# A change to a kernel

A Trainium2 kernel in raw Bass. Each change is traced through the code before it is run; then its result is given, and at the end why.

## The inputs

From the reference program:

~~~python
kernel_name = 'mk_vit_tower_d1_tok_img1024_r4_26cbeb'
~~~

The reference program's inputs, by name, type and shape:

~~~text
x: float32 [32, 3, 112, 112]
L0_tok_W: float32 [256, 768]
L0_tok_b: float32 [256]
L0_attn_w_attn: float32 [256, 768]
L0_attn_w_proj: float32 [256, 256]
L0_attn_lambda_q1: float32 [8]
L0_attn_lambda_q2: float32 [8]
L0_attn_lambda_k1: float32 [8]
L0_attn_lambda_k2: float32 [8]
L0_attn_gamma: float32 [16]
L0_ffn_Wg: float32 [16, 256]
L0_ffn_We_gate: float32 [16, 128, 256]
L0_ffn_We_up: float32 [16, 128, 256]
L0_ffn_We_down: float32 [16, 256, 128]
L0_ffn_Ws_gate: float32 [512, 256]
L0_ffn_Ws_up: float32 [512, 256]
L0_ffn_Ws_down: float32 [256, 512]
L0_ffn_Wsg: float32 [1, 256]
~~~

## The kernel

This version passes the check below. Parts that the changes do not touch are left out, as marked.

~~~python
from contextlib import ExitStack
import concourse.bass as bass
from concourse import mybir
F32 = mybir.dt.float32
F32R = mybir.dt.float32r
BF16 = mybir.dt.bfloat16
I32 = mybir.dt.int32
U32 = mybir.dt.uint32
ALU = mybir.AluOpType
ACT = mybir.ActivationFunctionType
AX = mybir.AxisListType
IMAGES, S, D, PIX = 32, 49, 256, 768
TOK = IMAGES * S
TT = 2 * S
NT = TOK // TT
WTP = 3
KP = PIX // 128
KD = D // 128
HP = 8
VW = 34
SLOT = 64
PARTS = 6
QPART = (0, 0, 1, 1, 0, 2)
KPART = (0, 1, 0, 1, 2, 0)
CHUNK = 4 * S
NCHUNK = TOK // CHUNK
E, TOPK, HID, SH_HID = 16, 2, 128, 512
BLK = 128
NBLK = (TOK * TOPK + E * (BLK - 1)) // BLK
YR = 8
SH = 8 * S
NSH = TOK // SH
SH1 = 2
SB = SH_HID // 128
EGU = E * KD * 2 * HID
WE = EGU + E * D
SGU = SB * KD * 2 * HID
WSH = SGU + SB * D
STG = 1024
EPS = 1e-5
LAMBDA_INIT = 0.8 - 0.6
BIG = -1e30
C_ID = 0
C_UP = C_ID + 128
C_ONE = C_UP + 128
C_SEL = C_ONE + 128
C_MASK = C_SEL + 128
C_RESET = C_MASK + S
C_IOTA = C_RESET + E * NT
C_BLK = C_IOTA + E
C_END = C_BLK + NBLK
# ... lines 52 to 64 left out
def build(nc, xt, wt, tb, wa, wp, gam, lam, wg, we, wsh, cst, out):
    ctx = ExitStack()
    with ctx:
        V, A, T, G, SP = nc.vector, nc.scalar, nc.tensor, nc.gpsimd, nc.sync
        def sem(name):
            return ctx.enter_context(nc.semaphore(name))
        def bc(ap, shape):
            return ap.broadcast_to(shape)
        slots_x = nc.dram_tensor("slots_x", (NBLK * BLK, D), F32, kind="Internal").ap()
        slots_y = nc.dram_tensor("slots_y", (NBLK * BLK, D), F32, kind="Internal").ap()
        h2_dram = nc.dram_tensor("h2_dram", (TOK, D), F32, kind="Internal").ap()
        acc_dram = nc.dram_tensor("acc_dram", (TOK, D), F32, kind="Internal").ap()
        def keep(name, shape, dt=F32):
            return ctx.enter_context(nc.sbuf_tensor(name, shape, dt))
        cs = keep("cs", [128, C_END])
        ident = cs[:, C_ID:C_ID + 128]
        hn2 = keep("hn2", [TT, NT, D])
        hn2T_h = keep("hn2T_h", [128, KD, TOK], F32R)
        hn2T_l = keep("hn2T_l", [128, KD, TOK], F32R)
        logits = keep("logits", [TT, NT, E + 1])
# ... lines 85 to 92 left out
        def ea(name, shape, dt=F32):
            return early.enter_context(nc.sbuf_tensor(name, shape, dt))
# ... lines 95 to 98 left out
        wp_h = ea("wp_h", [128, 2, D], F32R)
        wp_l = ea("wp_l", [128, 2, D], F32R)
        wg_sb = ea("wg_sb", [128, KD, E + 1])
# ... lines 102 to 119 left out
        def fa(name, shape, dt=F32):
            return first.enter_context(nc.sbuf_tensor(name, shape, dt))
# ... lines 122 to 138 left out
        parts = ea("parts", [128, 4, 3, CHUNK], BF16)
        rest = [ea(f"rest{n}", [128, CHUNK]) for n in range(2)]
# ... lines 141 to 144 left out
        PT = [ea(f"PT{n}", [TT, 4, 128]) for n in range(2)]
        rz = ea("rz", [128, 8])
        on = ea("on", [128, 8, 16])
# ... lines 148 to 157 left out
        ao = ea("ao", [128, 2, HP, 16])
        aT_h = ea("aT_h", [128, 2, 2, S], F32R)
        aT_l = ea("aT_l", [128, 2, 2, S], F32R)
        h2 = [ea(f"h2{n}", [TT, D]) for n in range(2)]
        hn2w = [ea(f"hn2w{n}", [TT, D]) for n in range(2)]
        st2 = ea("st2", [TT, 6])
        mv2 = ea("mv2", [TT, 2])
        ve2 = ea("ve2", [TT, 1])
        ln2 = ea("ln2", [TT, 1])
        q0 = ea("q0", [TT, 1])
        q1 = ea("q1", [TT, 1])
        q2 = ea("q2", [TT, 1])
        q3 = ea("q3", [TT, 1])
        rs2 = ea("rs2", [TT, 1])
        h2T = ea("h2T", [128, KD, TT])
        early.close()
        def la(name, shape, dt=F32):
            return ctx.enter_context(nc.sbuf_tensor(name, shape, dt))
# ... lines 176 to 186 left out
        def ma(name, shape, dt=F32):
            return middle.enter_context(nc.sbuf_tensor(name, shape, dt))
# ... lines 189 to 224 left out
        bank = [ctx.enter_context(nc.psum_tensor(f"bank{n}", [128, 512], F32)) for n in range(8)]
# ... lines 226 to 243 left out
        qk_made, part0, rest1, part1, part2 = (sem(n) for n in ("qk_made", "part0", "rest1", "part1", "part2"))
# ... lines 245 to 252 left out
        ao_done, ao_turned, aT_hi, aT_lo, projected = (
            sem(n) for n in ("ao_done", "ao_turned", "aT_hi", "aT_lo", "projected"))
        h2_done, st2_done, mv2_done, ve2_done, ln2_done, q0_done = (
            sem(n) for n in ("h2_done", "st2_done", "mv2_done", "ve2_done", "ln2_done", "q0_done"))
        hn2_kept = sem("hn2_kept")
        newton2, hn2_done, hn2_turned, h2T_done, h2T_hi, h2T_lo = (
            sem(n) for n in ("newton2", "hn2_done", "hn2_turned", "h2T_done", "h2T_hi", "h2T_lo"))
        gated, logit_done = sem("gated"), sem("logit_done")
# ... lines 261 to 280 left out
        def need(eng, s, value):
            if isinstance(value, int) and value <= 0:
                return
            eng.wait_ge(s, value)
        NZ = NBLK * BLK // (128 * 5)
        assert NZ == NT // 2
        NW, NS = WE // STG, WSH // STG
        SPLITS = ((0, 1), (2,), (3, 4), (5,))
        assert NW == SH1 * 6
        def pipeline(eng, steps, count, mod, lead, lag, begin=None):
            def turn(b, q):
                if begin and q == 0:
                    begin(b)
                for ahead, step in steps:
                    if isinstance(b, int) and not 0 <= b + ahead < count:
                        continue
                    step(b + ahead, (q + ahead) % mod)
            for b in range(-lead, 4):
                turn(b, b % mod)
            with eng.Fori(4 // mod, count // mod - 1) as t:
                for q in range(mod):
                    turn(mod * t + q, q)
            for b in range(count - mod, count + lag):
                turn(b, b % mod)
        def embedding(eng, steps):
            pipeline(eng, steps, NT, 2, 1, 2)
        def blocks(eng, steps, begin=None):
            pipeline(eng, steps, NBLK, 4, 1, 2, begin)
        POSTS = {0: [("P", -2)], 1: [("N", -2)], 2: [("G", -2), ("R", -1)], 3: [("A", -1)],
                 4: [("P", -1)], 5: [("N", -1)], 6: [("G", -1), ("R", 0)], 7: [("A", 0)]}
        def attention(eng, steps, qk, post):
            def half(c, k, cc, last):
                for item in steps:
                    if item == "rest":
                        if k < 4 and not last:
                            qk(c + 1, k, 1 - cc)
                        for what, ahead in POSTS.get(k, ()):
                            tile = 2 * c + ahead
                            if not (isinstance(tile, int) and tile < 0):
                                post(what, tile, ahead % 2, c, k, last)
                        continue
                    lag, step = item
                    c_, k_, cc_ = (c, k - lag, cc) if k >= lag else (c - 1, k - lag + 8, 1 - cc)
                    if not (isinstance(c_, int) and c_ < 0) and k_ < 8:
                        step(c_, k_, cc_)
            def chunk(c, cc, last=False):
                for k in range(8):
                    half(c, k, cc, last)
            chunk(0, 0)
            chunk(1, 1)
            with eng.Fori(1, NCHUNK // 2 - 1) as s:
                chunk(2 * s, 0)
                chunk(2 * s + 1, 1)
            chunk(NCHUNK - 2, 0)
            chunk(NCHUNK - 1, 1, last=True)
            half(NCHUNK - 1, 8, 1, True)
            half(NCHUNK - 1, 9, 1, True)
            for what, tile in (("P", NT - 2), ("N", NT - 2), ("G", NT - 2), ("R", NT - 1), ("A", NT - 1),
                               ("P", NT - 1), ("N", NT - 1), ("G", NT - 1)):
                post(what, tile, tile % 2, NCHUNK - 1, 8, True)
        block = ctx.enter_context(nc.Block())
        @block.sync
        def _(sp):
            def row(value):
                return value if isinstance(value, int) else sp.snap(value)
            def load_x(i, b):
                r = row(i * 128)
                need(sp, x_lo, i - 1)
                need(sp, x_hi, i - 1)
                sp.dma_start(xr[b][:].rearrange("p k t -> p (k t)"), xt[bass.ds(r, 128), :]).then_inc(x_in[b], 16)
# ... lines 351 to 391 left out
            def chunk(c, cc, last=False):
                if not last:
                    stack(c + 1, 1 - cc)
                for p in range(2):
                    if not (isinstance(c, int) and c == 0):
                        store_h2(2 * c - 2 + p, p)
                    if not last:
                        load_vx(2 * p, c + 1)
                        load_vx(2 * p + 1, c + 1)
            def store_h2(pair, b):
                r = row(pair * TT)
                sp.wait_ge(h2_done, pair + 1)
                sp.dma_start(h2_dram[bass.ds(r, TT), :], h2[b][:]).then_inc(h2_out[b], 16)
# ... lines 405 to 411 left out
            store_h2(NT - 2, 0)
            store_h2(NT - 1, 1)
            sp.wait_ge(logit_done, NT)
            for b in range(2):
                sp.wait_ge(h2_out[b], 16 * NT // 2)
            def stage(n, b, weights, at):
                at = row(at)
                need(sp, w_lo, n - 2)
                sp.dma_start(stg[b][:], weights[:, bass.ds(at, STG)]).then_inc(stg_in[b], 16)
            def load_h2r(t, b):
                r = row(t * TT)
                need(sp, sh_acc, t - 1)
                sp.dma_start(h2r[b][:], h2_dram[bass.ds(r, TT), :]).then_inc(h2_in[b], 16)
            def store_acc(t, b):
                r = row(t * TT)
                sp.wait_ge(sh_acc, t + 1)
                sp.dma_start(acc_dram[bass.ds(r, TT), :], acc[b][:]).then_inc(acc_out[b], 16)
            def shared_tiles(c, last):
                for tt in range(4):
                    if not (last and tt >= 2):
                        load_h2r(4 * c + tt + 2, tt % 2)
                    store_acc(4 * c + tt, tt % 2)
# ... lines 434 to 443 left out
            def load_block(b, q):
                r = row(b * BLK)
                need(sp, b_turned, b - 3)
                sp.dma_start(bx[q][:], slots_x[bass.ds(r, BLK), :]).then_inc(bx_in[q], 16)
            def store_block(b, q):
                r = row(b * BLK)
                sp.wait_ge(b_ykept, b + 1)
                sp.dma_start(slots_y[bass.ds(r, BLK), :], by[q][:]).then_inc(by_out[q], 16)
# ... lines 452 to 464 left out
            def load_acc(t, par):
                sp.wait_ge(acc_out[par], 16 * (t // 2 + 1))
                need(sp, part_sum, t - 1)
                sp.dma_start(accr[par][:], acc_dram[t * TT:(t + 1) * TT, :]).then_inc(acc_in[par], 16)
            def store_out(t, par):
                sp.wait_ge(fin_done, t + 1)
                sp.dma_start(out[t * TT:(t + 1) * TT, :], fin[par][:]).then_inc(fin_out[par], 16)
# ... lines 472 to 485 left out
        def _(pool):
            def split_lo(i, b):
                pool.wait_ge(x_hi, i + 1)
                need(pool, embedded, i - 1)
                G.tensor_tensor(x_l[b][:], xr[b][:], x_h[b][:].bitcast(F32), ALU.subtract).then_inc(x_lo, 1)
            split_lo(0, 0)
            split_lo(1, 1)
            with pool.Fori(1, NT // 2) as t:
                split_lo(2 * t, 0)
                split_lo(2 * t + 1, 1)
            G.memset(zero[:], 0.0).then_inc(pool_init, 1)
            G.memset(three[:], 3.0).then_inc(pool_init, 1)
            G.memset(woff[:], 0).then_inc(pool_init, 1)
            G.memset(vst[:, :, :, 32:VW], 1.0).then_inc(pool_init, 1)
            for n in range(4):
                G.memset(vx[n][:], 0.0).then_inc(pool_init, 1)
            zx = slots_x.rearrange("(n p r) d -> n p (r d)", p=128, r=5)
            def norm_tile(tile, b):
                pool.wait_ge(att_done, 4 * tile + 4)
                need(pool, ms_done, tile)
                a = att[b][:].rearrange("p i h d -> p (i h) d")
                G.tensor_tensor(sq[:], a, a, ALU.mult).then_inc(sq_done, 1)
                pool.wait_ge(r0_done, tile + 1)
                G.tensor_tensor(nt1[:], r0[:], r0[:], ALU.mult).then_inc(newton, 1)
                pool.wait_ge(newton, 4 * tile + 1)
                G.tensor_tensor(nt2[:], nt1[:], ms2[:], ALU.mult).then_inc(newton, 1)
                pool.wait_ge(newton, 4 * tile + 2)
                G.tensor_tensor(nt3[:], three[:], nt2[:], ALU.subtract).then_inc(newton, 1)
                pool.wait_ge(newton, 4 * tile + 3)
                G.tensor_tensor(rr[:], r0[:], nt3[:], ALU.mult).then_inc(newton, 1)
                pool.wait_ge(newton, 4 * tile + 4)
                need(pool, ao_turned, tile)
                G.tensor_tensor(ao[:].rearrange("p i h d -> p (i h) d"), a,
                                bc(rr[:].unsqueeze(2), [128, 2 * HP, 16]), ALU.mult).then_inc(ao_done, 1)
            pool.wait_ge(pool_init, 8)
            with pool.Fori(0, NZ) as t:
                G.dma_start(zx[bass.ds(t, 1)].rearrange("a p n -> (a p) n"), zero[:]).then_inc(zeroed, 16)
                norm_tile(2 * t, 0)
                norm_tile(2 * t + 1, 1)
            pool.wait_ge(slots_known, 1)
            pool.wait_ge(zeroed, 16 * NZ)
            for k in range(TOPK):
                for i in range(NT):
                    G.indirect_dma_start(out=slots_x, out_offset=bass.IndirectOffsetOnAxis(ap=slot_u[:, k, i:i + 1], axis=0),
                                         in_=hn2[:, i, :], in_offset=None).then_inc(scattered, 16)
            for q in range(4):
                pool.wait_ge(by_out[q], 16 * NBLK // 4)
            for i in range(NT):
                if i >= YR:
                    pool.wait_ge(fin_done, i - YR + 1)
                for k in range(TOPK):
                    G.indirect_dma_start(out=hn2[:, TOPK * (i % YR) + k, :], out_offset=None, in_=slots_y,
                                         in_offset=bass.IndirectOffsetOnAxis(ap=slot_u[:, k, i:i + 1], axis=0)).then_inc(y_in[i % YR], 16)
        @block.scalar
        def _(act):
# ... lines 541 to 554 left out
            def split_wa(i, b):
                if isinstance(i, int) and i == 2:
                    act.wait_ge(wa_in, 16)
                    A.activation(wa_h[:], war[:], ACT.Copy).then_inc(wa_hi, 1)
            def guess(i, b):
# ... lines 560 to 562 left out
                need(act, h_newton, 3 * i - 3)
                A.activation(y1[b][:], ln1[b][:], ACT.Exp, scale=-0.5).then_inc(h_guess, 1)
            def keep_hT(i, b):
                act.wait_ge(hn_turned, i + 1)
                A.activation(hT_h[:, :, bass.ds(i * TT, TT)],
                             bank[4 + b][:, 0:KD * TT].rearrange("p (k t) -> p k t", k=KD), ACT.Copy).then_inc(hT_hi, 1)
            embedding(act, [(1, split_x), (0, guess), (-2, keep_hT), (0, split_wa)])
            act.wait_ge(lam_b, 1)
            A.activation(laml[:], lam2[:], ACT.Exp).then_inc(lam_c, 1)
            act.wait_ge(wp_g, 1)
            A.activation(wp_h[:], wpg[:], ACT.Copy).then_inc(wp_hi, 1)
            def qk(c, m, cc):
                act.wait_ge(qk_made, 4 * c + m + 1)
                need(act, stacked[1 - cc], 192 * (c + cc))
                A.activation(parts[:, m, 0, :], bank[6 + m % 2][:, 0:CHUNK], ACT.Copy,
                             scale=0.125 if m < 2 else 1.0).then_inc(part0, 1)
                act.wait_ge(rest1, 4 * c + m + 1)
                A.activation(parts[:, m, 1, :], rest[m % 2][:], ACT.Copy).then_inc(part1, 1)
            for m in range(4):
                qk(0, m, 0)
            act.wait_ge(pool_init, 8)
            for i in range(NT):
                act.wait_ge(v_made, i + 1)
                A.activation(vst[:, i, :, 0:32], bank[4 + i % 2][0:TT, 0:D].rearrange("p (h n) -> p h n", h=HP),
                             ACT.Copy).then_inc(v_kept, 1)
            def exp_half(c, k, cc):
                u, b = 8 * c + k, k % 2
                act.wait_ge(turned, u + 1)
                need(act, weighed, u - 1)
                A.activation(PT[b][:].rearrange("p a t -> p (a t)"), bank[2 + b][0:TT, :], ACT.Exp).then_inc(exped, 1)
            def post(what, tile, b, c, k, last):
                if what == "R":
                    act.wait_ge(ms2_done, tile + 1)
                    A.activation(lnr[:], ms2[:], ACT.Ln).then_inc(ln_done, 1)
                    act.wait_ge(ln_done, tile + 1)
                    need(act, newton, 4 * tile)
                    A.activation(r0[:], lnr[:], ACT.Exp, scale=-0.5).then_inc(r0_done, 1)
                elif what == "A":
                    act.wait_ge(ao_turned, tile + 1)
                    need(act, projected, tile)
                    A.activation(aT_h[:], bank[6][:, 0:256].rearrange("p (i j t) -> p j i t", i=2, j=2)[:, :, :, 0:S],
                                 ACT.Copy).then_inc(aT_hi, 1)
                elif what == "P":
                    act.wait_ge(ve2_done, tile + 1)
                    A.activation(ln2[:], ve2[:], ACT.Ln).then_inc(ln2_done, 1)
                    act.wait_ge(ln2_done, tile + 1)
                    need(act, newton2, 4 * tile)
                    A.activation(q0[:], ln2[:], ACT.Exp, scale=-0.5).then_inc(q0_done, 1)
                elif what == "N":
                    act.wait_ge(hn2_done, tile + 1)
                    A.activation(hn2[:, bass.ds(tile, 1), :].rearrange("p a n -> p (a n)"), hn2w[b][:], ACT.Copy).then_inc(hn2_kept, 1)
                    act.wait_ge(hn2_turned, tile + 1)
                    need(act, h2T_lo, tile)
                    need(act, gated, tile)
                    A.activation(h2T[:].rearrange("p k t -> p (k t)"), bank[6][:, 0:KD * TT], ACT.Copy).then_inc(h2T_done, 1)
            attention(act, [(1, exp_half), "rest"], qk=qk, post=post)
            act.wait_ge(gate_diff, 1)
            A.activation(ed[:], dl[:], ACT.Exp).then_inc(e_exp, 1)
            A.activation(ez[:], logits[:, :, E], ACT.Exp, scale=-1.0).then_inc(e_exp, 1)
            def split_hi(n, b, dst):
                act.wait_ge(stg_in[b], 16 * ((n - b) // 3 + 1) if isinstance(n, int) else 16 * (n + 1))
                A.activation(dst, stg[b][:], ACT.Copy).then_inc(w_hi, 1)
            for n in range(NS):
                split_hi(n, n, wsh_h[:, n * STG:(n + 1) * STG])
# ... lines 627 to 640 left out
            def block_hi(b, q):
                par = q % 2
                act.wait_ge(b_turned, b + 1)
                need(act, b_gu, b - 1)
                A.activation(bxT_h[par][:].rearrange("p k t -> p (k t)"), bank[par][:, 0:D], ACT.Copy).then_inc(b_hi, 1)
            def block_silu(b, q):
                par = q % 2
                act.wait_ge(b_gu, b + 1)
                need(act, b_h, b - 1)
                A.activation(bsg[par][:], bank[2 + par][:, 0:HID], ACT.Silu).then_inc(b_silu, 1)
            def block_hhi(b, q):
                par = q % 2
                act.wait_ge(b_hturned, b + 1)
                need(act, b_y, b - 1)
                A.activation(bhT_h[par][:], bank[4 + par][:, 0:BLK], ACT.Copy).then_inc(b_hhi, 1)
            def block_keep(b, q):
                act.wait_ge(b_y, b + 1)
                need(act, by_out[q], 4 * b - 4 * q)
                A.activation(by[q][:], bank[6 + q % 2][:, 0:D], ACT.Copy).then_inc(b_ykept, 1)
# ... lines 660 to 663 left out
        def _(dve):
# ... lines 665 to 670 left out
            def h_of(i):
                return h[:, bass.ds(i, 1), :].rearrange("p a n -> p (a n)")
            def embed_out(i, b):
                dve.wait_ge(embedded, i + 1)
                V.tensor_tensor(h_of(i), bank[6 + b][0:TT, 0:D], bias[:], ALU.add).then_inc(h_done, 1)
            def stats(i, b):
                dve.wait_ge(small_in, 64)
                dve.wait_ge(h_done, i + 1)
                V.bn_stats(st1[b][:], h_of(i)).then_inc(h_stats, 1)
            def aggregate(i, b):
                dve.wait_ge(small_in, 64)
                dve.wait_ge(h_stats, i + 1)
                V.bn_aggr(mv1[b][:], st1[b][:]).then_inc(h_aggr, 1)
            def variance(i, b):
                dve.wait_ge(h_aggr, i + 1)
                V.tensor_scalar(ve1[b][:], mv1[b][:, 1:2], EPS, None, ALU.add).then_inc(h_var, 1)
            def newton_a(i, b):
                dve.wait_ge(h_guess, i + 1)
                V.scalar_tensor_tensor(yx1[b][:], y1[b][:], ve1[b][:], y1[b][:], ALU.mult, ALU.mult).then_inc(h_newton, 1)
            def newton_b(i, b):
                dve.wait_ge(h_newton, 3 * i + 1)
                V.tensor_scalar(yn1[b][:], yx1[b][:], -0.5, 1.5, ALU.mult, ALU.add).then_inc(h_newton, 1)
            def newton_c(i, b):
                dve.wait_ge(h_newton, 3 * i + 2)
                V.tensor_tensor(rs1[b][:], y1[b][:], yn1[b][:], ALU.mult).then_inc(h_newton, 1)
            def norm(i, b):
                dve.wait_ge(h_newton, 3 * i + 3)
                need(dve, hn_turned, i - 1)
                V.tensor_scalar(hn[b][:], h_of(i), mv1[b][:, 0:1], rs1[b][:], ALU.subtract, ALU.mult).then_inc(hn_done, 1)
            def keep_lo(i, b):
                dve.wait_ge(hT_hi, i + 1)
                V.tensor_tensor(hT_l[:, :, bass.ds(i * TT, TT)],
                                bank[4 + b][:, 0:KD * TT].rearrange("p (k t) -> p k t", k=KD),
                                hT_h[:, :, bass.ds(i * TT, TT)].bitcast(F32), ALU.subtract).then_inc(hT_lo, 1)
            def split_wa(i, b):
                if isinstance(i, int) and i == 2:
                    dve.wait_ge(wa_hi, 1)
                    V.tensor_tensor(wa_l[:], war[:], wa_h[:].bitcast(F32), ALU.subtract).then_inc(wa_lo, 1)
            embedding(dve, [(-1, newton_a), (0, embed_out), (-1, newton_b), (0, stats), (-1, newton_c), (0, aggregate),
                            (-1, norm), (0, variance), (-2, keep_lo), (0, split_wa)])
            V.tensor_tensor(lamt[:], lam_sb[:, 0:2, :], lam_sb[:, 2:4, :], ALU.mult).then_inc(lam_a, 1)
            dve.wait_ge(lam_a, 1)
            V.tensor_reduce(lam2[:], lamt[:], AX.X, ALU.add).then_inc(lam_b, 1)
            dve.wait_ge(lam_c, 1)
            V.tensor_tensor(lamd[:], laml[:, 1:2], laml[:, 0:1], ALU.subtract).then_inc(lam_d, 1)
# ... lines 716 to 723 left out
            V.tensor_copy(up_bf[:], cs[:, C_UP:C_UP + 128]).then_inc(init_done, 1)
            dve.wait_ge(wp_hi, 1)
            V.tensor_tensor(wp_l[:], wpg[:], wp_h[:].bitcast(F32), ALU.subtract).then_inc(wp_lo, 1)
            def qk(c, m, cc):
                scale = 0.125 if m < 2 else 1.0
                dve.wait_ge(part0, 4 * c + m + 1)
                V.scalar_tensor_tensor(rest[m % 2][:], bank[6 + m % 2][:, 0:CHUNK], scale, parts[:, m, 0, :],
                                       ALU.mult, ALU.subtract).then_inc(rest1, 1)
                dve.wait_ge(part1, 4 * c + m + 1)
                V.tensor_tensor(parts[:, m, 2, :], rest[m % 2][:], parts[:, m, 1, :], ALU.subtract).then_inc(part2, 1)
            for m in range(4):
                qk(0, m, 0)
            dve.wait_ge(lam_e, 1)
            def halves(c, k):
                return 8 * c + k, k % 2, bank[k % 2][:, 0:8 * S].rearrange("p (m s) -> p m s", m=8)
            def row_max(c, k, cc):
                u, b, s3 = halves(c, k)
                dve.wait_ge(scored, u + 1)
                V.tensor_reduce(smax[b][:], s3, AX.X, ALU.max).then_inc(maxed, 1)
# ... lines 743 to 748 left out
            def products(b):
                return bank[4 + b][:, 0:4 * 2 * VW].rearrange("p (m n) -> p m n", n=VW)
            def row_sums(c, k, cc):
                u, b = 8 * c + k, k % 2
                dve.wait_ge(weighed, u + 1)
                V.reciprocal(rz[:], products(b)[:, :, 32]).then_inc(rz_done, 1)
# ... lines 755 to 761 left out
            def difference(c, k, cc):
# ... lines 763 to 765 left out
                need(dve, ao_done, tile - 1)
                V.scalar_tensor_tensor(att[tb_][:, img, 4 * b:4 * b + 4, :], o4[:, :, 1, :], neglam[:, 0:1], o4[:, :, 0, :],
                                       ALU.mult, ALU.add).then_inc(att_done, 1)
            def newton_step(s, tile, x, y0, a1, a2, a3, y):
                V.tensor_tensor(a1, y0, y0, ALU.mult).then_inc(s, 1)
                dve.wait_ge(s, 4 * tile + 1)
                V.tensor_tensor(a2, a1, x, ALU.mult).then_inc(s, 1)
                dve.wait_ge(s, 4 * tile + 2)
                V.tensor_scalar(a3, a2, -0.5, 1.5, ALU.mult, ALU.add).then_inc(s, 1)
                dve.wait_ge(s, 4 * tile + 3)
                V.tensor_tensor(y, y0, a3, ALU.mult).then_inc(s, 1)
            def post(what, tile, b, c, k, last):
                if what == "R":
                    dve.wait_ge(sq_done, tile + 1)
                    V.tensor_reduce(ms[:], sq[:], AX.X, ALU.add).then_inc(ms_done, 1)
                    dve.wait_ge(ms_done, tile + 1)
                    V.tensor_scalar(ms2[:], ms[:], 1.0 / 16.0, EPS, ALU.mult, ALU.add).then_inc(ms2_done, 1)
                elif what == "A":
                    dve.wait_ge(aT_hi, tile + 1)
                    V.tensor_tensor(aT_l[:], bank[6][:, 0:256].rearrange("p (i j t) -> p j i t", i=2, j=2)[:, :, :, 0:S],
                                    aT_h[:].bitcast(F32), ALU.subtract).then_inc(aT_lo, 1)
                elif what == "P":
                    dve.wait_ge(projected, tile + 1)
                    need(dve, h2_out[b], 8 * tile - 8 * b)
                    V.tensor_tensor(h2[b][:], bank[7][0:TT, 0:D], h[:, bass.ds(tile, 1), :].rearrange("p a n -> p (a n)"),
                                    ALU.add).then_inc(h2_done, 1)
                    dve.wait_ge(h2_done, tile + 1)
                    V.bn_stats(st2[:], h2[b][:]).then_inc(st2_done, 1)
                    dve.wait_ge(small_in, 64)
                    dve.wait_ge(st2_done, tile + 1)
                    V.bn_aggr(mv2[:], st2[:]).then_inc(mv2_done, 1)
                    dve.wait_ge(mv2_done, tile + 1)
                    V.tensor_scalar(ve2[:], mv2[:, 1:2], EPS, None, ALU.add).then_inc(ve2_done, 1)
                    dve.wait_ge(q0_done, tile + 1)
                    newton_step(newton2, tile, ve2[:], q0[:], q1[:], q2[:], q3[:], rs2[:])
                    dve.wait_ge(newton2, 4 * tile + 4)
                    need(dve, hn2_turned, tile - 1)
                    need(dve, hn2_kept, tile - 1)
                    V.tensor_scalar(hn2w[b][:], h2[b][:], mv2[:, 0:1], rs2[:],
                                    ALU.subtract, ALU.mult).then_inc(hn2_done, 1)
                elif what == "N":
                    dve.wait_ge(h2T_done, tile + 1)
                    tok = bass.ds(tile * TT, TT)
                    V.tensor_copy(hn2T_h[:, :, tok], h2T[:]).then_inc(h2T_hi, 1)
                    dve.wait_ge(h2T_hi, tile + 1)
                    V.tensor_tensor(hn2T_l[:, :, tok], h2T[:], hn2T_h[:, :, tok].bitcast(F32), ALU.subtract).then_inc(h2T_lo, 1)
                elif what == "G":
                    dve.wait_ge(gated, tile + 1)
                    V.tensor_copy(logits[:, bass.ds(tile, 1), :].rearrange("p a n -> p (a n)"),
                                  bank[7][0:TT, 0:E + 1]).then_inc(logit_done, 1)
            attention(dve, [(0, row_max), (2, row_sums), (0, centre), (2, normalise), "rest", (2, difference)], qk=qk, post=post)
            dve.wait_ge(h2_out[0], 16 * NT // 2)
            dve.wait_ge(h2_out[1], 16 * NT // 2)
            dve.wait_ge(logit_done, NT)
            dve.wait_ge(zeroed, 16 * NZ)
            done = [0]
            def link(ins):
                done[0] += 1
                ins.then_inc(routing, 1)
                dve.wait_ge(routing, done[0])
# ... lines 826 to 898 left out
            def block_lo(b, q):
                par = q % 2
                dve.wait_ge(b_hi, b + 1)
                V.tensor_tensor(bxT_l[par][:].rearrange("p k t -> p (k t)"), bank[par][:, 0:D],
                                bxT_h[par][:].rearrange("p k t -> p (k t)").bitcast(F32), ALU.subtract).then_inc(b_lo, 1)
            def block_h(b, q):
                par = q % 2
                dve.wait_ge(b_silu, b + 1)
                need(dve, b_hturned, b - 1)
                V.tensor_tensor(bh[par][:], bsg[par][:], bank[2 + par][:, HID:2 * HID], ALU.mult).then_inc(b_h, 1)
            def block_hlo(b, q):
                par = q % 2
                dve.wait_ge(b_hhi, b + 1)
                V.tensor_tensor(bhT_l[par][:], bank[4 + par][:, 0:BLK], bhT_h[par][:].bitcast(F32), ALU.subtract).then_inc(b_hlo, 1)
# ... lines 913 to 929 left out
        def _(pe):
            def product(out, pairs):
                n = 3 * len(pairs)
                for m, (lh, ll, rh, rl) in enumerate(pairs):
                    for q, (a, b) in enumerate(((lh, rh), (lh, rl), (ll, rh))):
                        last = T.matmul(out, a, b, start=(3 * m + q == 0), stop=(3 * m + q == n - 1))
                return last
# ... lines 937 to 955 left out
            pe.wait_ge(hT_lo, NT)
            def qk(c, m, cc):
                need(pe, rest1, 4 * c + m - 1)
                need(pe, (aT_lo, h2_done, h2T_done, logit_done)[m], 2 * c - 3)
                tok = bass.ds(c * CHUNK, CHUNK)
                w = slice(m * 128, (m + 1) * 128)
                product(bank[6 + m % 2][:, 0:CHUNK], [(wa_h[:, k, w], wa_l[:, k, w], hT_h[:, k, tok], hT_l[:, k, tok])
                                                      for k in range(KD)]).then_inc(qk_made, 1)
# ... lines 964 to 986 left out
            def turn(c, k, cc):
                u, b = 8 * c + k, k % 2
                pe.wait_ge(centred, u + 1)
                need(pe, exped, u - 1)
                for m in range(4):
                    last = T.transpose(bank[2 + b][0:TT, m * 128:(m + 1) * 128], Sm[b][:, m, :], ident)
                last.then_inc(turned, 1)
# ... lines 994 to 1000 left out
                    last = T.matmul(bank[4 + b][:, m * 2 * VW:(m + 1) * 2 * VW].rearrange("p (j n) -> p j n", j=2), PT[b][:, m, :],
                                    vx[n][:, :, h0:h0 + VW], start=True, stop=True)
                last.then_inc(weighed, 1)
            def post(what, tile, b, c, k, last):
                made6 = 4 * c + 4 + (1, 1, 3, 3, 3, 3, 3, 3)[k] if not last else 4 * NCHUNK
                made7 = 4 * c + 4 + (0, 2, 2, 4, 4, 4, 4, 4)[k] if not last else 4 * NCHUNK
                if what == "A":
                    pe.wait_ge(ao_done, tile + 1)
                    pe.wait_ge(rest1, made6)
                    need(pe, h2T_done, tile)
                    for i in range(2):
                        end = T.transpose(bank[6][:, i * 128:(i + 1) * 128], ao[:, i, :, :].rearrange("p h d -> p (h d)"), ident)
                    end.then_inc(ao_turned, 1)
                elif what == "P":
                    pe.wait_ge(aT_lo, tile + 1)
                    pe.wait_ge(rest1, made7)
                    need(pe, logit_done, tile)
                    product(bank[7][0:TT, 0:D], [(aT_h[:, j].rearrange("p i t -> p (i t)"), aT_l[:, j].rearrange("p i t -> p (i t)"), wp_h[:, j, :], wp_l[:, j, :])
                                                 for j in range(2)]).then_inc(projected, 1)
                elif what == "N":
                    pe.wait_ge(hn2_done, tile + 1)
                    pe.wait_ge(rest1, made6)
                    pe.wait_ge(aT_lo, tile + 1)
                    for k_ in range(KD):
                        end = T.transpose(bank[6][:, k_ * TT:(k_ + 1) * TT], hn2w[b][:, k_ * 128:(k_ + 1) * 128], ident[0:TT, 0:TT])
                    end.then_inc(hn2_turned, 1)
                elif what == "G":
                    pe.wait_ge(h2T_done, tile + 1)
                    pe.wait_ge(rest1, made7)
                    pe.wait_ge(h2_done, tile + 1)
                    for k_ in range(KD):
                        end = T.matmul(bank[7][0:TT, 0:E + 1], h2T[:, k_, :], wg_sb[:, k_, :], start=(k_ == 0), stop=(k_ == KD - 1))
                    end.then_inc(gated, 1)
            attention(pe, [(0, scores), (1, turn), (2, weigh), "rest"], qk=qk, post=post)
            pe.wait_ge(chosen, 1)
            rhs = both[:].rearrange("p e i -> p (e i)")
            T.matmul(bank[0][0:TT, 0:E * NT], up_bf[0:TT, 0:TT], rhs, start=True, stop=True)
            T.matmul(bank[1][0:TT, 0:E * NT], one_bf[0:TT, 0:TT], rhs, start=True, stop=True).then_inc(counted, 1)
            pe.wait_ge(slots_known, 1)
            pe.wait_ge(w_lo, NS)
# ... lines 1041 to 1102 left out
def kernel(**inputs):
# ... lines 1104 to 1108 left out
    P_, G_ = 16, 7
# ... lines 1110 to 1115 left out
    def gate_up(w):
        return w.reshape(w.shape[0], 2 * HID, KD, 128).transpose(3, 0, 2, 1).reshape(128, -1)
    arrays = {
# ... lines 1119 to 1123 left out
        "gam": np.tile(a["L0_attn_gamma"], HP).reshape(128, 1),
# ... lines 1125 to 1132 left out
    aps = [nc.dram_tensor(k, v.shape, mb.dt.from_np(v.dtype), kind="ExternalInput").ap() for k, v in arrays.items()]
    aps.append(nc.dram_tensor("out", (TOK, D), F32, kind="ExternalOutput").ap())
# ... lines 1135 to 1138 left out
~~~

## The check

Each version is built for the chip and then run in the instruction-level simulator with its race detector on. The run must end, and the outputs must be finite and agree with the reference within bounds. A version can fail by a data race, a semaphore race, a deadlock, NaN or inf, wrong values, a read of memory that it has not written, or a refusal by the build. The simulator fills memory that was never written with NaN and refuses most reads of bytes that still belong to an earlier tile.

## Change 1, to the kernel above

~~~diff
--- before.py
+++ after.py
@@ -303,41 +303,38 @@
             for b in range(count - mod, count + lag):
                 turn(b, b % mod)
         def embedding(eng, steps):
-            pipeline(eng, steps, NT, 2, 1, 2)
+            pipeline(eng, steps, NT, 2, 1, 3)
         def blocks(eng, steps, begin=None):
             pipeline(eng, steps, NBLK, 4, 1, 2, begin)
-        POSTS = {0: [("P", -2)], 1: [("N", -2)], 2: [("G", -2), ("R", -1)], 3: [("A", -1)],
-                 4: [("P", -1)], 5: [("N", -1)], 6: [("G", -1), ("R", 0)], 7: [("A", 0)]}
-        def attention(eng, steps, qk, post):
+        POSTS = (("N", -3),), (("A", -2),), (("P", -2),), (("n", -2), ("G", -3), ("R", -1)), \
+            (("N", -2),), (("A", -1),), (("P", -1),), (("n", -1), ("G", -2), ("R", 0))
+        def attention(eng, *steps):
             def half(c, k, cc, last):
-                for item in steps:
-                    if item == "rest":
-                        if k < 4 and not last:
-                            qk(c + 1, k, 1 - cc)
-                        for what, ahead in POSTS.get(k, ()):
+                for kind, *lag, step in steps:
+                    if kind == "half":
+                        back = k < lag[0]
+                        c_, k_, cc_ = (c - 1, k - lag[0] + 8, 1 - cc) if back else (c, k - lag[0], cc)
+                        if not isinstance(c_, int) or 0 <= c_ < NCHUNK:
+                            step(c_, k_, cc_)
+                    elif kind == "qk":
+                        m = k - lag[0]
+                        if 0 <= m < 4 and not last:
+                            step(c + 1, m, 1 - cc)
+                    else:
+                        for what, ahead in POSTS[k]:
                             tile = 2 * c + ahead
-                            if not (isinstance(tile, int) and tile < 0):
-                                post(what, tile, ahead % 2, c, k, last)
-                        continue
-                    lag, step = item
-                    c_, k_, cc_ = (c, k - lag, cc) if k >= lag else (c - 1, k - lag + 8, 1 - cc)
-                    if not (isinstance(c_, int) and c_ < 0) and k_ < 8:
-                        step(c_, k_, cc_)
-            def chunk(c, cc, last=False):
+                            if not isinstance(tile, int) or 0 <= tile < NT:
+                                step(what, tile, ahead % 2, c, k)
+            def chunk(c, cc):
                 for k in range(8):
-                    half(c, k, cc, last)
+                    half(c, k, cc, isinstance(c, int) and c >= NCHUNK - 1)
             chunk(0, 0)
             chunk(1, 1)
             with eng.Fori(1, NCHUNK // 2 - 1) as s:
                 chunk(2 * s, 0)
                 chunk(2 * s + 1, 1)
-            chunk(NCHUNK - 2, 0)
-            chunk(NCHUNK - 1, 1, last=True)
-            half(NCHUNK - 1, 8, 1, True)
-            half(NCHUNK - 1, 9, 1, True)
-            for what, tile in (("P", NT - 2), ("N", NT - 2), ("G", NT - 2), ("R", NT - 1), ("A", NT - 1),
-                               ("P", NT - 1), ("N", NT - 1), ("G", NT - 1)):
-                post(what, tile, tile % 2, NCHUNK - 1, 8, True)
+            for c in range(NCHUNK - 2, NCHUNK + 2):
+                chunk(c, c % 2)
         block = ctx.enter_context(nc.Block())
         @block.sync
         def _(sp):
@@ -412,6 +409,7 @@
             store_h2(NT - 2, 0)
             store_h2(NT - 1, 1)
             sp.wait_ge(logit_done, NT)
+            sp.wait_ge(h2T_lo, NT)
             for b in range(2):
                 sp.wait_ge(h2_out[b], 16 * NT // 2)
             def stage(n, b, weights, at):
@@ -566,20 +564,22 @@
                 act.wait_ge(hn_turned, i + 1)
                 A.activation(hT_h[:, :, bass.ds(i * TT, TT)],
                              bank[4 + b][:, 0:KD * TT].rearrange("p (k t) -> p k t", k=KD), ACT.Copy).then_inc(hT_hi, 1)
-            embedding(act, [(1, split_x), (0, guess), (-2, keep_hT), (0, split_wa)])
+            embedding(act, [(1, split_x), (-1, guess), (-3, keep_hT), (0, split_wa)])
             act.wait_ge(lam_b, 1)
             A.activation(laml[:], lam2[:], ACT.Exp).then_inc(lam_c, 1)
             act.wait_ge(wp_g, 1)
             A.activation(wp_h[:], wpg[:], ACT.Copy).then_inc(wp_hi, 1)
-            def qk(c, m, cc):
+            def part_0(c, m, cc):
                 act.wait_ge(qk_made, 4 * c + m + 1)
                 need(act, stacked[1 - cc], 192 * (c + cc))
                 A.activation(parts[:, m, 0, :], bank[6 + m % 2][:, 0:CHUNK], ACT.Copy,
                              scale=0.125 if m < 2 else 1.0).then_inc(part0, 1)
+            def part_1(c, m, cc):
                 act.wait_ge(rest1, 4 * c + m + 1)
                 A.activation(parts[:, m, 1, :], rest[m % 2][:], ACT.Copy).then_inc(part1, 1)
             for m in range(4):
-                qk(0, m, 0)
+                part_0(0, m, 0)
+                part_1(0, m, 0)
             act.wait_ge(pool_init, 8)
             for i in range(NT):
                 act.wait_ge(v_made, i + 1)
@@ -590,7 +590,7 @@
                 act.wait_ge(turned, u + 1)
                 need(act, weighed, u - 1)
                 A.activation(PT[b][:].rearrange("p a t -> p (a t)"), bank[2 + b][0:TT, :], ACT.Exp).then_inc(exped, 1)
-            def post(what, tile, b, c, k, last):
+            def post(what, tile, b, c, k):
                 if what == "R":
                     act.wait_ge(ms2_done, tile + 1)
                     A.activation(lnr[:], ms2[:], ACT.Ln).then_inc(ln_done, 1)
@@ -600,22 +600,27 @@
                 elif what == "A":
                     act.wait_ge(ao_turned, tile + 1)
                     need(act, projected, tile)
-                    A.activation(aT_h[:], bank[6][:, 0:256].rearrange("p (i j t) -> p j i t", i=2, j=2)[:, :, :, 0:S],
+                    A.activation(aT_h[:], bank[6 + b][:, 0:256].rearrange("p (i j t) -> p j i t", i=2, j=2)[:, :, :, 0:S],
                                  ACT.Copy).then_inc(aT_hi, 1)
                 elif what == "P":
                     act.wait_ge(ve2_done, tile + 1)
                     A.activation(ln2[:], ve2[:], ACT.Ln).then_inc(ln2_done, 1)
                     act.wait_ge(ln2_done, tile + 1)
-                    need(act, newton2, 4 * tile)
+                    need(act, newton2, 3 * tile)
                     A.activation(q0[:], ln2[:], ACT.Exp, scale=-0.5).then_inc(q0_done, 1)
                 elif what == "N":
-                    act.wait_ge(hn2_done, tile + 1)
-                    A.activation(hn2[:, bass.ds(tile, 1), :].rearrange("p a n -> p (a n)"), hn2w[b][:], ACT.Copy).then_inc(hn2_kept, 1)
                     act.wait_ge(hn2_turned, tile + 1)
                     need(act, h2T_lo, tile)
                     need(act, gated, tile)
-                    A.activation(h2T[:].rearrange("p k t -> p (k t)"), bank[6][:, 0:KD * TT], ACT.Copy).then_inc(h2T_done, 1)
-            attention(act, [(1, exp_half), "rest"], qk=qk, post=post)
+                    A.activation(h2T[:].rearrange("p k t -> p (k t)"), bank[6 + b][:, 0:KD * TT], ACT.Copy).then_inc(h2T_done, 1)
+                    A.activation(hn2[:, bass.ds(tile, 1), :].rearrange("p a n -> p (a n)"), hn2w[b][:], ACT.Copy).then_inc(hn2_kept, 1)
+                    act.wait_ge(h2T_done, tile + 1)
+                    A.activation(hn2T_h[:, :, bass.ds(tile * TT, TT)], h2T[:], ACT.Copy).then_inc(h2T_hi, 1)
+                elif what == "G":
+                    act.wait_ge(gated, tile + 1)
+                    A.activation(logits[:, bass.ds(tile, 1), :].rearrange("p a n -> p (a n)"),
+                                 bank[7 - b][0:TT, 0:E + 1], ACT.Copy).then_inc(logit_done, 1)
+            attention(act, ("qk", 0, part_0), ("half", 1, exp_half), ("qk", 0, part_1), ("post", post))
             act.wait_ge(gate_diff, 1)
             A.activation(ed[:], dl[:], ACT.Exp).then_inc(e_exp, 1)
             A.activation(ez[:], logits[:, :, E], ACT.Exp, scale=-1.0).then_inc(e_exp, 1)
@@ -707,7 +712,7 @@
                     dve.wait_ge(wa_hi, 1)
                     V.tensor_tensor(wa_l[:], war[:], wa_h[:].bitcast(F32), ALU.subtract).then_inc(wa_lo, 1)
             embedding(dve, [(-1, newton_a), (0, embed_out), (-1, newton_b), (0, stats), (-1, newton_c), (0, aggregate),
-                            (-1, norm), (0, variance), (-2, keep_lo), (0, split_wa)])
+                            (-1, norm), (0, variance), (-3, keep_lo), (0, split_wa)])
             V.tensor_tensor(lamt[:], lam_sb[:, 0:2, :], lam_sb[:, 2:4, :], ALU.mult).then_inc(lam_a, 1)
             dve.wait_ge(lam_a, 1)
             V.tensor_reduce(lam2[:], lamt[:], AX.X, ALU.add).then_inc(lam_b, 1)
@@ -724,15 +729,16 @@
             V.tensor_copy(up_bf[:], cs[:, C_UP:C_UP + 128]).then_inc(init_done, 1)
             dve.wait_ge(wp_hi, 1)
             V.tensor_tensor(wp_l[:], wpg[:], wp_h[:].bitcast(F32), ALU.subtract).then_inc(wp_lo, 1)
-            def qk(c, m, cc):
-                scale = 0.125 if m < 2 else 1.0
+            def qk_rest(c, m, cc):
                 dve.wait_ge(part0, 4 * c + m + 1)
-                V.scalar_tensor_tensor(rest[m % 2][:], bank[6 + m % 2][:, 0:CHUNK], scale, parts[:, m, 0, :],
+                V.scalar_tensor_tensor(rest[m % 2][:], bank[6 + m % 2][:, 0:CHUNK], 0.125 if m < 2 else 1.0, parts[:, m, 0, :],
                                        ALU.mult, ALU.subtract).then_inc(rest1, 1)
+            def part_2(c, m, cc):
                 dve.wait_ge(part1, 4 * c + m + 1)
                 V.tensor_tensor(parts[:, m, 2, :], rest[m % 2][:], parts[:, m, 1, :], ALU.subtract).then_inc(part2, 1)
             for m in range(4):
-                qk(0, m, 0)
+                qk_rest(0, m, 0)
+                part_2(0, m, 0)
             dve.wait_ge(lam_e, 1)
             def halves(c, k):
                 return 8 * c + k, k % 2, bank[k % 2][:, 0:8 * S].rearrange("p (m s) -> p m s", m=8)
@@ -766,15 +772,7 @@
                 need(dve, ao_done, tile - 1)
                 V.scalar_tensor_tensor(att[tb_][:, img, 4 * b:4 * b + 4, :], o4[:, :, 1, :], neglam[:, 0:1], o4[:, :, 0, :],
                                        ALU.mult, ALU.add).then_inc(att_done, 1)
-            def newton_step(s, tile, x, y0, a1, a2, a3, y):
-                V.tensor_tensor(a1, y0, y0, ALU.mult).then_inc(s, 1)
-                dve.wait_ge(s, 4 * tile + 1)
-                V.tensor_tensor(a2, a1, x, ALU.mult).then_inc(s, 1)
-                dve.wait_ge(s, 4 * tile + 2)
-                V.tensor_scalar(a3, a2, -0.5, 1.5, ALU.mult, ALU.add).then_inc(s, 1)
-                dve.wait_ge(s, 4 * tile + 3)
-                V.tensor_tensor(y, y0, a3, ALU.mult).then_inc(s, 1)
-            def post(what, tile, b, c, k, last):
+            def post(what, tile, b, c, k):
                 if what == "R":
                     dve.wait_ge(sq_done, tile + 1)
                     V.tensor_reduce(ms[:], sq[:], AX.X, ALU.add).then_inc(ms_done, 1)
@@ -782,13 +780,12 @@
                     V.tensor_scalar(ms2[:], ms[:], 1.0 / 16.0, EPS, ALU.mult, ALU.add).then_inc(ms2_done, 1)
                 elif what == "A":
                     dve.wait_ge(aT_hi, tile + 1)
-                    V.tensor_tensor(aT_l[:], bank[6][:, 0:256].rearrange("p (i j t) -> p j i t", i=2, j=2)[:, :, :, 0:S],
+                    V.tensor_tensor(aT_l[:], bank[6 + b][:, 0:256].rearrange("p (i j t) -> p j i t", i=2, j=2)[:, :, :, 0:S],
                                     aT_h[:].bitcast(F32), ALU.subtract).then_inc(aT_lo, 1)
                 elif what == "P":
                     dve.wait_ge(projected, tile + 1)
                     need(dve, h2_out[b], 8 * tile - 8 * b)
-                    V.tensor_tensor(h2[b][:], bank[7][0:TT, 0:D], h[:, bass.ds(tile, 1), :].rearrange("p a n -> p (a n)"),
-                                    ALU.add).then_inc(h2_done, 1)
+                    V.tensor_tensor(h2[b][:], bank[7 - b][0:TT, 0:D], h_of(tile), ALU.add).then_inc(h2_done, 1)
                     dve.wait_ge(h2_done, tile + 1)
                     V.bn_stats(st2[:], h2[b][:]).then_inc(st2_done, 1)
                     dve.wait_ge(small_in, 64)
@@ -796,24 +793,24 @@
                     V.bn_aggr(mv2[:], st2[:]).then_inc(mv2_done, 1)
                     dve.wait_ge(mv2_done, tile + 1)
                     V.tensor_scalar(ve2[:], mv2[:, 1:2], EPS, None, ALU.add).then_inc(ve2_done, 1)
+                elif what == "n":
                     dve.wait_ge(q0_done, tile + 1)
-                    newton_step(newton2, tile, ve2[:], q0[:], q1[:], q2[:], q3[:], rs2[:])
-                    dve.wait_ge(newton2, 4 * tile + 4)
+                    V.scalar_tensor_tensor(q1[:], q0[:], ve2[:], q0[:], ALU.mult, ALU.mult).then_inc(newton2, 1)
+                    dve.wait_ge(newton2, 3 * tile + 1)
+                    V.tensor_scalar(q2[:], q1[:], -0.5, 1.5, ALU.mult, ALU.add).then_inc(newton2, 1)
+                    dve.wait_ge(newton2, 3 * tile + 2)
+                    V.tensor_tensor(rs2[:], q0[:], q2[:], ALU.mult).then_inc(newton2, 1)
+                    dve.wait_ge(newton2, 3 * tile + 3)
                     need(dve, hn2_turned, tile - 1)
                     need(dve, hn2_kept, tile - 1)
                     V.tensor_scalar(hn2w[b][:], h2[b][:], mv2[:, 0:1], rs2[:],
                                     ALU.subtract, ALU.mult).then_inc(hn2_done, 1)
                 elif what == "N":
-                    dve.wait_ge(h2T_done, tile + 1)
+                    dve.wait_ge(h2T_hi, tile + 1)
                     tok = bass.ds(tile * TT, TT)
-                    V.tensor_copy(hn2T_h[:, :, tok], h2T[:]).then_inc(h2T_hi, 1)
-                    dve.wait_ge(h2T_hi, tile + 1)
                     V.tensor_tensor(hn2T_l[:, :, tok], h2T[:], hn2T_h[:, :, tok].bitcast(F32), ALU.subtract).then_inc(h2T_lo, 1)
-                elif what == "G":
-                    dve.wait_ge(gated, tile + 1)
-                    V.tensor_copy(logits[:, bass.ds(tile, 1), :].rearrange("p a n -> p (a n)"),
-                                  bank[7][0:TT, 0:E + 1]).then_inc(logit_done, 1)
-            attention(dve, [(0, row_max), (2, row_sums), (0, centre), (2, normalise), "rest", (2, difference)], qk=qk, post=post)
+            attention(dve, ("half", 0, row_max), ("half", 3, row_sums), ("half", 0, centre), ("half", 3, normalise),
+                      ("qk", 1, part_2), ("qk", 0, qk_rest), ("post", post), ("half", 3, difference))
             dve.wait_ge(h2_out[0], 16 * NT // 2)
             dve.wait_ge(h2_out[1], 16 * NT // 2)
             dve.wait_ge(logit_done, NT)
@@ -956,7 +953,7 @@
             pe.wait_ge(hT_lo, NT)
             def qk(c, m, cc):
                 need(pe, rest1, 4 * c + m - 1)
-                need(pe, (aT_lo, h2_done, h2T_done, logit_done)[m], 2 * c - 3)
+                need(pe, (h2_done, h2T_done, aT_lo, h2_done)[m], 2 * c + (-4, -4, -3, -3)[m])
                 tok = bass.ds(c * CHUNK, CHUNK)
                 w = slice(m * 128, (m + 1) * 128)
                 product(bank[6 + m % 2][:, 0:CHUNK], [(wa_h[:, k, w], wa_l[:, k, w], hT_h[:, k, tok], hT_l[:, k, tok])
@@ -1001,37 +998,38 @@
                     last = T.matmul(bank[4 + b][:, m * 2 * VW:(m + 1) * 2 * VW].rearrange("p (j n) -> p j n", j=2), PT[b][:, m, :],
                                     vx[n][:, :, h0:h0 + VW], start=True, stop=True)
                 last.then_inc(weighed, 1)
-            def post(what, tile, b, c, k, last):
-                made6 = 4 * c + 4 + (1, 1, 3, 3, 3, 3, 3, 3)[k] if not last else 4 * NCHUNK
-                made7 = 4 * c + 4 + (0, 2, 2, 4, 4, 4, 4, 4)[k] if not last else 4 * NCHUNK
+            def post(what, tile, b, c, k):
+                made = 4 * (c + 1) + min(k, 4) if not isinstance(c, int) else min(4 * (c + 1) + min(k, 4), 4 * NCHUNK)
                 if what == "A":
                     pe.wait_ge(ao_done, tile + 1)
-                    pe.wait_ge(rest1, made6)
-                    need(pe, h2T_done, tile)
+                    pe.wait_ge(rest1, made)
                     for i in range(2):
-                        end = T.transpose(bank[6][:, i * 128:(i + 1) * 128], ao[:, i, :, :].rearrange("p h d -> p (h d)"), ident)
+                        end = T.transpose(bank[6 + b][:, i * 128:(i + 1) * 128], ao[:, i, :, :].rearrange("p h d -> p (h d)"), ident)
                     end.then_inc(ao_turned, 1)
                 elif what == "P":
                     pe.wait_ge(aT_lo, tile + 1)
-                    pe.wait_ge(rest1, made7)
-                    need(pe, logit_done, tile)
-                    product(bank[7][0:TT, 0:D], [(aT_h[:, j].rearrange("p i t -> p (i t)"), aT_l[:, j].rearrange("p i t -> p (i t)"), wp_h[:, j, :], wp_l[:, j, :])
-                                                 for j in range(2)]).then_inc(projected, 1)
+                    if b == 0:
+                        pe.wait_ge(rest1, made)
+                    else:
+                        need(pe, h2T_done, tile)
+                    product(bank[7 - b][0:TT, 0:D], [(aT_h[:, j].rearrange("p i t -> p (i t)"), aT_l[:, j].rearrange("p i t -> p (i t)"), wp_h[:, j, :], wp_l[:, j, :])
+                                                     for j in range(2)]).then_inc(projected, 1)
                 elif what == "N":
                     pe.wait_ge(hn2_done, tile + 1)
-                    pe.wait_ge(rest1, made6)
-                    pe.wait_ge(aT_lo, tile + 1)
+                    need(pe, logit_done, tile)
                     for k_ in range(KD):
-                        end = T.transpose(bank[6][:, k_ * TT:(k_ + 1) * TT], hn2w[b][:, k_ * 128:(k_ + 1) * 128], ident[0:TT, 0:TT])
+                        end = T.transpose(bank[6 + b][:, k_ * TT:(k_ + 1) * TT], hn2w[b][:, k_ * 128:(k_ + 1) * 128], ident[0:TT, 0:TT])
                     end.then_inc(hn2_turned, 1)
                 elif what == "G":
                     pe.wait_ge(h2T_done, tile + 1)
-                    pe.wait_ge(rest1, made7)
-                    pe.wait_ge(h2_done, tile + 1)
+                    if b == 0:
+                        pe.wait_ge(aT_lo, min(tile + 2, NT) if isinstance(tile, int) else tile + 2)
+                    else:
+                        pe.wait_ge(rest1, made)
                     for k_ in range(KD):
-                        end = T.matmul(bank[7][0:TT, 0:E + 1], h2T[:, k_, :], wg_sb[:, k_, :], start=(k_ == 0), stop=(k_ == KD - 1))
+                        end = T.matmul(bank[7 - b][0:TT, 0:E + 1], h2T[:, k_, :], wg_sb[:, k_, :], start=(k_ == 0), stop=(k_ == KD - 1))
                     end.then_inc(gated, 1)
-            attention(pe, [(0, scores), (1, turn), (2, weigh), "rest"], qk=qk, post=post)
+            attention(pe, ("qk", 0, qk), ("post", post), ("half", 0, scores), ("half", 1, turn), ("half", 2, weigh))
             pe.wait_ge(chosen, 1)
             rhs = both[:].rearrange("p e i -> p (e i)")
             T.matmul(bank[0][0:TT, 0:E * NT], up_bf[0:TT, 0:TT], rhs, start=True, stop=True)
~~~

### Trace

1. The diff, in order.
 - `embedding`: lag 2 becomes 3.
 - `POSTS`: a tuple of eight entries, with a new "n". `attention` takes ("half"/"qk"/"post") items; chunks 8 and 9 replace the explicit tail.
 - SP: adds a wait `h2T_lo >= NT`.
 - ACT: `guess` moves to -1 and `keep_hT` to -3. `qk` splits into `part_0` and `part_1`. A and N read `bank[6 + b]`. `newton2` counts 3 per tile. ACT now writes `hn2T_h` and `logits`.
 - DVE: `keep_lo` at -3, `part_2` at lag 1, row_sums/normalise/difference at lag 3, "P" split into "P" and "n", `q3` unused.
 - PE: new waits in `qk`; A and N use `bank[6+b]`, P and G use `bank[7-b]`; item order is qk, post, scores, turn, weigh.

2. Embedding ranges. NT=16, mod=2. Unrolled b=-1..3, loop t=2..6 gives b=4..13, tail b=14..18. A step at -3 reaches 15 at b=18 and 1 at b=4; a step at +1 reaches 14 in the loop. All tiles are covered once.
 Can `variance(b)` overwrite `ve1` under `guess(b-2)`? `newton_a(b-2)` at turn b-1 waited for `h_guess`, so no. `y1`: `guess(i)` needs `h_newton >= 3i-3`, which is tile i-2 complete.
 Does DVE `newton_a(b-1)` hang? It needs ACT `guess(b-1)` in turn b, which needs `h_var` from DVE turn b-1. No cycle there. `keep_hT(b-3)` follows older turns, and `keep_lo(b-3)` follows `keep_hT(b-3)`.

3. Attention coverage. NCHUNK=8, loop s=1,2 gives c=2..5; the others are 0,1 and 6..9. `POSTS` has eight entries. c=0: only R(0). c=1: A0 P0 n0 R1 N0 A1 P1 n1 G0 R2. c=8: N13 A14 P14 n14 G13 R15 N14 A15 P15 n15 G14. c=9: N15, then G15 at k=3. Every tile occurs once, in order. Halves with c_=8 are excluded; c=8, k<3 finishes c_=7. `part_2` at k=4 gives m=3, and `last` is true only from c=7, so chunk 7's parts are made in c=6.

4. PSUM banks 6 and 7, PE order in chunk c.
 Bank 6: qk0, A(2c-2), qk2, G(2c-3), N(2c-2), P(2c-1). Bank 7: N(2c-3), qk1, P(2c-2), qk3, A(2c-1), G(2c-2).
 Does each writer wait for the previous readers?
 - qk0 of c'=c+1: `h2_done >= 2c'-4 = 2c-2`, so P(2c-3) is read.
 - A(2c-2): `rest1 >= 4(c+1)+1`, so qk0 is read; `rest1` follows `part0`, so ACT is out too.
 - qk2: `aT_lo >= 2c-1`. G(2c-3): `made` adds 3, covering qk2. N(2c-2): `logit_done >= 2c-2`. P(2c-1): `h2T_done >= 2c-1`.
 - N(2c-3): `logit_done >= 2c-3`. qk1: `h2T_done >= 2c-2`. P(2c-2): `made` adds 2. qk3: `h2_done >= 2c-1`. A(2c-1): adds 4. G(2c-2): `aT_lo >= 2c`.
 The steady state is ordered.

5. First trips, where a post is skipped. At c=1, k=4, N(0) writes bank 6 and G(-1) is absent, so the previous user is qk2 of chunk 2, which needs `rest1` 11. `need(pe, logit_done, 0)` is empty. `hn2_done >= 1` remains: DVE "n"(0) runs at k=3 after `qk_rest(2,2)` (k=2) and `qk_rest(2,3)`; the Trainium skill calls the DVE queue strict FIFO. That closes it. qk0 of chunk 2 needs `rest1 >= 7`, the m=2 product of chunk 1. A(1): `rest1 >= 12`.

6. Last trips, without qk, c=7. `made` is 32, the final value.
 - A(12) on bank 6 after P(11): PE's own N(11) waited `hn2_done >= 12`, later than `h2_done` 12.
 - P(12) on bank 7 after N(11): it waits `aT_lo >= 13`; DVE A(12) follows DVE N(11), which waited for `h2T_hi` 12, hence `h2T_done` 12.
 - G(11) on bank 6 after A(12): PE's P(12) waited `aT_lo >= 13`.
 - A(13) on bank 7 after P(12): N(12) waited `hn2_done >= 13`.
 At c=8, G(14) waits `aT_lo >= min(16,16)`. At c=9, G(15) on bank 6 after P(15): N(15) waited `hn2_done >= 16`. The tail is closed.

7. Deadlock: PE posts precede `scores(k)`, so may lean only on DVE work of stage k-1 or older. A at k=1 needs qk0's rest (DVE k=0). P at k=2 needs qk1's rest and A's `aT_lo` (both k=1). G at k=3 needs rest m=2 (k=2). N at k=4 needs "n" (k=3) and ACT G (k=3). P at k=6 needs A (k=5). N(2c-3) at k=0 needs "n" of the previous k=7.
 ACT stage k: `part_0(k)`, `exp_half(k-1)` on `turned(k-1)` from PE stage k, `part_1(k)` on DVE stage k. DVE "n" at k=3 waits for `q0_done` from ACT k=2.
 A(2c-2) needs `ao_done` for that tile; R(2c-2) is at the previous k=7. Is `att` complete by then? The tile's fourth half is k=3, its difference at k=6, before R at k=7; the odd tile's is at k=2, before k=3.
 `difference` for tile 2c starts at k=3 and needs `ao_done >= 2c-1`, available. SP: `store_h2(2c-1)` waits for P at k=6; P(2c+1) needs that store a chunk later. No cycle in the printed lines; bodies of stack, load_vx, scores and weigh are partly or wholly left out.

8. SBUF reuse.
 - `rest[m%2]`: `qk_rest(m)` at k=m follows `part_2(m-2)` at k=m-1, which waited for `part1`, so ACT's read is finished.
 - `h2T`: ACT needs `h2T_lo >= tile` and `gated >= tile`; N(2c-2) at k=4 after G(2c-3) at k=3. The new ACT copy waits for `h2T_done`, and DVE waits for `h2T_hi`.
 - `hn2w[b]`: "n" needs `hn2_turned` and `hn2_kept >= tile-1`, covering tile-2. ACT's keep now follows `hn2_turned`, which implies `hn2_done`.
 - `q0`: `newton2 >= 3*tile` is all three steps of earlier tiles. `ve2`: "n" waited for `q0_done` before the next P rewrites it. `mv2`, `rs2` and `h2` are rewritten by DVE after "n".
 - `aT_h` needs `projected >= tile`; `aT_l` follows `aT_hi`.

9. Hand-over after attention. Early buffers are reused by SP loads. `logit_done` now comes from ACT, so it no longer covers DVE's last `h2T` read; the added `sp.wait_ge(h2T_lo, NT)` does. The last ACT keep of `hn2` precedes `logit_done` on a FIFO queue. DVE waits for `logit_done`; ACT waits for `gate_diff`. `hn2T_h` reaches PE through `h2T_hi`, DVE and `w_lo`.
 Each touched counter has one incrementing engine.

10. Legality and values. ACT may read PSUM and write fp32 SBUF. `hn2T_h` is F32R written by a Copy, like `hT_h`, and the low part is computed from the value stored. The Newton step q0*(1.5-0.5*q0²*ve2) is algebraically the same. `h_of` is defined in the same DVE body. No buffer grows.

11. Weighing: no printed line leaves an unordered pair or cycle. The riskiest accesses are N(0) into bank 6 without a `rest1` wait, closed by `hn2_done` behind `qk_rest` on DVE, and DVE's last `h2T` read, closed by SP's new wait. The remaining risk lies in left-out bodies. The forecast is that it passes.

Verdict before the run: it passes the check (chance of passing: 85 in 100).

### Result

The version passed the check.

## Why change 1 passed

A near version failed with a data race:

~~~text
RaceCondition: Single-core race (core 0)
WRITE(stg0) without proper synchronization with prior op READ(h2T) which is DVE instruction #798, but this WRITE is only synchronized with DVE instructions through #797. The current op is SDMA packets on HWDGE queue of SP (qSPDynamicHW) engines 0,1,2,3,4,5,6,7,8,9,10,11,12,13,14,15 (#298 on engine 0).
Prior Instruction I-3932 : DVE TensorTensor wait:S[h2T_hi]>=16 out=[dt.float32r@hn2T_l_set+1470:[[3136, 128], [1568, 2], [1, 98]]] in=[dt.float32@h2T_set:[[196, 128], [1, 196]], dt.float32@hn2T_h_set+1470:[[3136, 128], [1568, 2], [1, 98]]] op=AluOpType.subtract  update:S[h2T_lo]++1
[cut]
~~~

From that version to this one:

~~~diff
--- before.py
+++ after.py
@@ -410,4 +410,5 @@
             store_h2(NT - 1, 1)
             sp.wait_ge(logit_done, NT)
+            sp.wait_ge(h2T_lo, NT)
             for b in range(2):
                 sp.wait_ge(h2_out[b], 16 * NT // 2)
~~~

The easiest place to break is the hand-over of early SBUF to the staging loads. In the kernel before the change, DVE made both its last `h2T` read (the `hn2T_l` subtract, `h2T_lo`) and, after it on the same queue, the `logits` copy that raised `logit_done`. SP's `sp.wait_ge(logit_done, NT)` therefore covered both.

Now ACT raises `logit_done`. Its chain is `gated` from PE and `h2T_done` from ACT itself. The DVE subtract waits only for `h2T_hi` and is not in that chain, so `logit_done` at 16 says nothing about it.

The near version lacks only `sp.wait_ge(h2T_lo, NT)`. Its message names exactly this pair: the SP DMA `WRITE(stg0)` against `READ(h2T)` by DVE #798, I-3932, which waits `S[h2T_hi]>=16` and raises `h2T_lo`. The write was ordered only through #797. With the added wait, all 16 subtracts complete before `stage` issues its first load.

The deciding rule, from the message and the code, is that bytes that compute engines have read may be overwritten by another engine's DMA only after waits that cover each engine's last read of them. The same race on a chip was not run.

The PSUM rotation also holds in the printed code. For example, G(14) waits `aT_lo` 16 before it overwrites bank 7, which A(15) used.

The trace in hindsight. The forecast was right. Step 9 decided it: `logit_done` "no longer covers DVE's last `h2T` read" and the added SP wait does, which is the pair in the near version's message. The bank rotation in steps 4 to 6 recounts correctly, including `rest1` 11 for the third product of chunk 2 and 32 at the tail. 

Steps 2 and 7 partly rested on left-out bodies (`guess`, `turn_hn`, `embed`, `stack`, `load_vx`, `scores`, `weigh`), and step 9 on the left-out allocation of the late buffers and uses of `w_lo`. The pass settles these for the simulator, and the message confirms that `stg0` lies over `h2T`.

To carry over. When a change moves the increment of a semaphore to another engine, list every earlier access that the old engine's queue order let that semaphore cover, and check that each still has a wait before its buffer is reused.
